# First edge pass (layer 0): scaled one-hots moved into a four-deep buffer, one coefficient moved to the vector engine, four PSUM pairs and a lag of three tiles

A Trainium2 kernel in raw Bass, reviewed for correctness before it was run.

## The reference

~~~python
import numpy as np
import jax
import jax.numpy as jnp
def _softmax(x, axis=-1):
    return jax.nn.softmax(x, axis=axis)
def _gelu(x):
    return jax.nn.gelu(x, approximate=True)
def _silu(x):
    return jax.nn.silu(x)
def _sigmoid(x):
    return jax.nn.sigmoid(x)
def _layernorm(x, axis=-1, eps=1e-05):
    m = jnp.mean(x, axis=axis, keepdims=True)
    v = jnp.var(x, axis=axis, keepdims=True)
    return (x - m) / jnp.sqrt(v + eps)
def _scatter_add(tgt, idx, src, axis=0):
    return tgt.at[idx].add(src)
def _segment_sum(src, seg, n):
    return jax.ops.segment_sum(src, seg, n)
kernel_name = 'mk_gnn_preln_d4_gnn_r32_e81887'
def setup_inputs(seed: int=0):
    np.random.seed(seed)
    _w = jnp.asarray
    def _rec_inputs():
        import jax
        import jax.numpy as jnp
        _gk = jax.random.key(seed)
        x = -0.0003713 + 1 * jax.random.normal(jax.random.fold_in(_gk, 1), (3125, 256), jnp.float32)
        _s = jax.random.randint(jax.random.fold_in(_gk, 2), (25000,), 0, 3125, jnp.int32)
        _d = jax.random.randint(jax.random.fold_in(_gk, 3), (25000,), 0, 3125, jnp.int32)
        _loop = jnp.arange(3125, dtype=jnp.int32)
        src = jnp.concatenate([_s, _d, _loop])
        dst = jnp.concatenate([_d, _s, _loop])
        _o = jnp.argsort(dst, stable=True)
        src = src[_o]
        dst = dst[_o]
        edge_attr_10 = jax.random.uniform(jax.random.fold_in(_gk, 12), (53125, 10), jnp.float32, 0.0, 1)
        edge_attr_4 = 0.00109026 + 0.999989 * jax.random.normal(jax.random.fold_in(_gk, 13), (53125, 4), jnp.float32)
        edge_weight = jax.random.uniform(jax.random.fold_in(_gk, 15), (53125,), jnp.float32, 0.0, 1)
        return (x, src, dst, edge_attr_10, edge_attr_4, edge_weight)
    x, src, dst, edge_attr_10, edge_attr_4, edge_weight = _rec_inputs()
    def _L0_gnn_setup():
        import jax, jax.numpy as jnp
        import numpy as np
        MUL = 64
        N_NODES = 50000
        N_EDGES = 25000
        NUM_NEIGHBORS = 16.0
        SILU_NORM = 1.679177
        key = jax.random.key(seed)
        ks = jax.random.split(key, 9)
        node_in = jax.random.normal(ks[0], (N_NODES, 4 * MUL), dtype=jnp.float32)
        edge_src = jax.random.randint(ks[1], (N_EDGES,), 0, N_NODES)
        edge_dst = jax.random.randint(ks[2], (N_EDGES,), 0, N_NODES)
        edge_attr = jax.random.normal(ks[3], (N_EDGES, 4), dtype=jnp.float32)
        edge_len_emb = jax.random.uniform(ks[4], (N_EDGES, 10), dtype=jnp.float32)
        w_00_0 = jax.random.normal(ks[5], (MUL, MUL), dtype=jnp.float32)
        w_11_0 = jax.random.normal(ks[6], (MUL, MUL), dtype=jnp.float32)
        w_01_1 = jax.random.normal(ks[7], (MUL, MUL), dtype=jnp.float32)
        w_10_1 = jax.random.normal(ks[8], (MUL, MUL), dtype=jnp.float32)
        kf = jax.random.split(jax.random.fold_in(key, 1), 2)
        fc_w1 = jax.random.normal(kf[0], (10, 64), dtype=jnp.float32)
        fc_w2 = jax.random.normal(kf[1], (64, 1), dtype=jnp.float32)
        return {'node_in': node_in, 'edge_attr': edge_attr, 'edge_len_emb': edge_len_emb, 'w_00_0': w_00_0, 'w_11_0': w_11_0, 'w_01_1': w_01_1, 'w_10_1': w_10_1, 'fc_w1': fc_w1, 'fc_w2': fc_w2, 'edge_src': edge_src, 'edge_dst': edge_dst}
    _L0_gnn_all = _L0_gnn_setup()
    _L0_gnn_in = {k: v for k, v in _L0_gnn_all.items() if k in ('w_00_0', 'w_11_0', 'w_01_1', 'w_10_1', 'fc_w1', 'fc_w2')}
    del _L0_gnn_all
    def _L1_gnn_setup():
        import jax, jax.numpy as jnp
        import numpy as np
        N_NODES = 512
        D_FEAT = 256
        N_EDGES = 8192
        HIDDEN = 512
        D_OUT = 256
        key = jax.random.key(seed)
        ks = jax.random.split(key, 5)
        x = jax.random.normal(ks[0], (N_NODES, D_FEAT), dtype=jnp.float32)
        W1 = jax.random.normal(ks[1], (2 * D_FEAT, HIDDEN), dtype=jnp.float32) * (1.0 / np.sqrt(2 * D_FEAT))
        b1 = jnp.zeros((HIDDEN,), dtype=jnp.float32)
        W2 = jax.random.normal(ks[2], (HIDDEN, D_OUT), dtype=jnp.float32) * (1.0 / np.sqrt(HIDDEN))
        b2 = jnp.zeros((D_OUT,), dtype=jnp.float32)
        nn_index = jax.random.randint(ks[3], (2, N_EDGES), 0, N_NODES, dtype=jnp.int64)
        return {'x': x, 'W1': W1, 'b1': b1, 'W2': W2, 'b2': b2, 'nn_index': nn_index, 'k': 16}
    _L1_gnn_all = _L1_gnn_setup()
    _L1_gnn_in = {k: v for k, v in _L1_gnn_all.items() if k in ('W1', 'b1', 'W2', 'b2')}
    del _L1_gnn_all
    def _L2_gnn_setup():
        import jax, jax.numpy as jnp
        import numpy as np
        N = 50000
        E = 25000
        IN = 256
        HEADS = 8
        C = 32
        OUT = HEADS * C
        NEG_SLOPE = 0.2
        LN_EPS = 1e-05
        def _gat_layer(x, src, dst, W, att_src, att_dst, bias, ln_gamma, ln_beta):
            n = x.shape[0]
            h = (x @ W).reshape(n, HEADS, C)
            a_src = jnp.sum(h * att_src[None], axis=-1)
            a_dst = jnp.sum(h * att_dst[None], axis=-1)
            e = a_src[src] + a_dst[dst]
            e = jnp.where(e > 0, e, NEG_SLOPE * e)
            emax = jax.lax.stop_gradient(jax.ops.segment_max(e, dst, num_segments=n))
            ex = jnp.exp(e - emax[dst])
            denom = jax.ops.segment_sum(ex, dst, num_segments=n)
            alpha = ex / denom[dst]
            msg = h[src] * alpha[:, :, None]
            out = jax.ops.segment_sum(msg, dst, num_segments=n).reshape(n, OUT) + bias
            mu = jnp.mean(out, axis=-1, keepdims=True)
            var = jnp.var(out, axis=-1, keepdims=True)
            out = (out - mu) * jax.lax.rsqrt(var + LN_EPS) * ln_gamma + ln_beta
            return jax.nn.relu(out)
        key = jax.random.key(seed)
        ks = jax.random.split(key, 6)
        x = jax.random.normal(ks[0], (N, IN), dtype=jnp.float32)
        edge_index = jax.random.randint(ks[1], (2, E), 0, N, dtype=jnp.int64)
        W = jax.random.normal(ks[2], (IN, OUT), dtype=jnp.float32) / np.sqrt(IN)
        att_src = jax.random.normal(ks[3], (HEADS, C), dtype=jnp.float32) / np.sqrt(C)
        att_dst = jax.random.normal(ks[4], (HEADS, C), dtype=jnp.float32) / np.sqrt(C)
        bias = jnp.zeros((OUT,), dtype=jnp.float32)
        ln_gamma = jnp.ones((OUT,), dtype=jnp.float32)
        ln_beta = jnp.zeros((OUT,), dtype=jnp.float32)
        return {'x': x, 'edge_index': edge_index, 'W': W, 'att_src': att_src, 'att_dst': att_dst, 'bias': bias, 'ln_gamma': ln_gamma, 'ln_beta': ln_beta}
    _L2_gnn_all = _L2_gnn_setup()
    _L2_gnn_in = {k: v for k, v in _L2_gnn_all.items() if k in ('W', 'att_src', 'att_dst', 'bias', 'ln_gamma', 'ln_beta')}
    del _L2_gnn_all
    def _L3_gnn_setup():
        import jax, jax.numpy as jnp
        import numpy as np
        N = 50000
        E = 25000
        D_IN, D_HID, D_OUT = (256, 512, 256)
        LN_EPS = 1e-05
        def _layer_norm(x, g, b):
            mu = jnp.mean(x, axis=-1, keepdims=True)
            var = jnp.mean(jnp.square(x - mu), axis=-1, keepdims=True)
            return (x - mu) * jax.lax.rsqrt(var + LN_EPS) * g + b
        key = jax.random.key(seed)
        ks = jax.random.split(key, 8)
        return {'v': jax.random.normal(ks[0], (N, D_IN), dtype=jnp.float32), 'edge_weight': jax.random.uniform(ks[1], (E,), dtype=jnp.float32), 'epsilon': jnp.zeros((1, 1), dtype=jnp.float32), 'w1': jax.random.normal(ks[2], (D_HID, D_IN), dtype=jnp.float32) * (1.0 / np.sqrt(D_IN)), 'b1': jnp.zeros((D_HID,), dtype=jnp.float32), 'g1': jnp.ones((D_HID,), dtype=jnp.float32), 'beta1': jnp.zeros((D_HID,), dtype=jnp.float32), 'w2': jax.random.normal(ks[3], (D_OUT, D_HID), dtype=jnp.float32) * (1.0 / np.sqrt(D_HID)), 'b2': jnp.zeros((D_OUT,), dtype=jnp.float32), 'g2': jnp.ones((D_OUT,), dtype=jnp.float32), 'beta2': jnp.zeros((D_OUT,), dtype=jnp.float32), 'src': jax.random.randint(ks[4], (E,), 0, N, dtype=jnp.int32), 'dst': jax.random.randint(ks[5], (E,), 0, N, dtype=jnp.int32)}
    _L3_gnn_all = _L3_gnn_setup()
    _L3_gnn_in = {k: v for k, v in _L3_gnn_all.items() if k in ('epsilon', 'w1', 'b1', 'g1', 'beta1', 'w2', 'b2', 'g2', 'beta2')}
    del _L3_gnn_all
    return {'x': x, 'src': src, 'dst': dst, 'edge_attr_10': edge_attr_10, 'edge_attr_4': edge_attr_4, 'edge_weight': edge_weight, 'L0_gnn_w_00_0': _L0_gnn_in['w_00_0'], 'L0_gnn_w_11_0': _L0_gnn_in['w_11_0'], 'L0_gnn_w_01_1': _L0_gnn_in['w_01_1'], 'L0_gnn_w_10_1': _L0_gnn_in['w_10_1'], 'L0_gnn_fc_w1': _L0_gnn_in['fc_w1'], 'L0_gnn_fc_w2': _L0_gnn_in['fc_w2'], 'L1_gnn_W1': _L1_gnn_in['W1'], 'L1_gnn_b1': _L1_gnn_in['b1'], 'L1_gnn_W2': _L1_gnn_in['W2'], 'L1_gnn_b2': _L1_gnn_in['b2'], 'L2_gnn_W': _L2_gnn_in['W'], 'L2_gnn_att_src': _L2_gnn_in['att_src'], 'L2_gnn_att_dst': _L2_gnn_in['att_dst'], 'L2_gnn_bias': _L2_gnn_in['bias'], 'L2_gnn_ln_gamma': _L2_gnn_in['ln_gamma'], 'L2_gnn_ln_beta': _L2_gnn_in['ln_beta'], 'L3_gnn_epsilon': _L3_gnn_in['epsilon'], 'L3_gnn_w1': _L3_gnn_in['w1'], 'L3_gnn_b1': _L3_gnn_in['b1'], 'L3_gnn_g1': _L3_gnn_in['g1'], 'L3_gnn_beta1': _L3_gnn_in['beta1'], 'L3_gnn_w2': _L3_gnn_in['w2'], 'L3_gnn_b2': _L3_gnn_in['b2'], 'L3_gnn_g2': _L3_gnn_in['g2'], 'L3_gnn_beta2': _L3_gnn_in['beta2']}
def reference(x, src, dst, edge_attr_10, edge_attr_4, edge_weight, L0_gnn_w_00_0, L0_gnn_w_11_0, L0_gnn_w_01_1, L0_gnn_w_10_1, L0_gnn_fc_w1, L0_gnn_fc_w2, L1_gnn_W1, L1_gnn_b1, L1_gnn_W2, L1_gnn_b2, L2_gnn_W, L2_gnn_att_src, L2_gnn_att_dst, L2_gnn_bias, L2_gnn_ln_gamma, L2_gnn_ln_beta, L3_gnn_epsilon, L3_gnn_w1, L3_gnn_b1, L3_gnn_g1, L3_gnn_beta1, L3_gnn_w2, L3_gnn_b2, L3_gnn_g2, L3_gnn_beta2):
    import jax
    import jax.numpy as jnp
    def _L0_gnn_ref(node_in, edge_attr, edge_len_emb, w_00_0, w_11_0, w_01_1, w_10_1, fc_w1, fc_w2, edge_src, edge_dst):
        import jax, jax.numpy as jnp
        import numpy as np
        MUL = 64
        N_NODES = 50000
        N_EDGES = 25000
        NUM_NEIGHBORS = 16.0
        SILU_NORM = 1.679177
        src = node_in[edge_src]
        s0 = src[:, :MUL]
        s1 = src[:, MUL:].reshape(-1, MUL, 3)
        a0 = edge_attr[:, 0:1]
        a1 = edge_attr[:, 1:4]
        alpha = np.float32(1.0 / np.sqrt(2.0 * MUL))
        inv_sqrt3 = np.float32(1.0 / np.sqrt(3.0))
        out0 = alpha * (jnp.einsum('ei,io->eo', s0 * a0, w_00_0) + inv_sqrt3 * jnp.einsum('eim,em,io->eo', s1, a1, w_11_0))
        out1 = alpha * (jnp.einsum('ei,io,em->eom', s0, w_01_1, a1) + jnp.einsum('eim,io->eom', s1 * a0[:, :, None], w_10_1))
        msg_ang = jnp.concatenate([out0, out1.reshape(-1, 3 * MUL)], axis=1)
        h = jax.nn.silu(edge_len_emb @ fc_w1 / np.float32(np.sqrt(10.0))) * np.float32(SILU_NORM)
        msg_rad = h @ fc_w2 / np.float32(np.sqrt(64.0))
        messages = msg_ang * msg_rad
        agg = jax.ops.segment_sum(messages, edge_dst, num_segments=node_in.shape[0])
        return agg / np.float32(np.sqrt(NUM_NEIGHBORS))
    def _L1_gnn_ref(x, W1, b1, W2, b2, nn_index, k):
        import jax, jax.numpy as jnp
        import numpy as np
        N_NODES = 512
        D_FEAT = 256
        N_EDGES = 8192
        HIDDEN = 512
        D_OUT = 256
        num_nodes = x.shape[0]
        src = nn_index[0]
        tgt = nn_index[1]
        x_i = x[tgt]
        x_j = x[src]
        feat = jnp.concatenate([x_i, x_j - x_i], axis=-1)
        h = jax.nn.relu(feat @ W1 + b1)
        msg = h @ W2 + b2
        out = jax.ops.segment_sum(msg, tgt, num_segments=num_nodes)
        deg = jax.ops.segment_sum(jnp.ones((msg.shape[0], 1), dtype=msg.dtype), tgt, num_segments=num_nodes)
        return out / (deg + 1e-08)
    def _L2_gnn_ref(x, edge_index, W, att_src, att_dst, bias, ln_gamma, ln_beta):
        import jax, jax.numpy as jnp
        import numpy as np
        N = 50000
        E = 25000
        IN = 256
        HEADS = 8
        C = 32
        OUT = HEADS * C
        NEG_SLOPE = 0.2
        LN_EPS = 1e-05
        def _gat_layer(x, src, dst, W, att_src, att_dst, bias, ln_gamma, ln_beta):
            n = x.shape[0]
            h = (x @ W).reshape(n, HEADS, C)
            a_src = jnp.sum(h * att_src[None], axis=-1)
            a_dst = jnp.sum(h * att_dst[None], axis=-1)
            e = a_src[src] + a_dst[dst]
            e = jnp.where(e > 0, e, NEG_SLOPE * e)
            emax = jax.lax.stop_gradient(jax.ops.segment_max(e, dst, num_segments=n))
            ex = jnp.exp(e - emax[dst])
            denom = jax.ops.segment_sum(ex, dst, num_segments=n)
            alpha = ex / denom[dst]
            msg = h[src] * alpha[:, :, None]
            out = jax.ops.segment_sum(msg, dst, num_segments=n).reshape(n, OUT) + bias
            mu = jnp.mean(out, axis=-1, keepdims=True)
            var = jnp.var(out, axis=-1, keepdims=True)
            out = (out - mu) * jax.lax.rsqrt(var + LN_EPS) * ln_gamma + ln_beta
            return jax.nn.relu(out)
        n = x.shape[0]
        loops = jnp.arange(n, dtype=edge_index.dtype)
        src = jnp.concatenate([edge_index[0], loops])
        dst = jnp.concatenate([edge_index[1], loops])
        return _gat_layer(x, src, dst, W, att_src, att_dst, bias, ln_gamma, ln_beta)
    def _L3_gnn_ref(v, edge_weight, epsilon, w1, b1, g1, beta1, w2, b2, g2, beta2, src, dst):
        import jax, jax.numpy as jnp
        import numpy as np
        N = 50000
        E = 25000
        D_IN, D_HID, D_OUT = (256, 512, 256)
        LN_EPS = 1e-05
        def _layer_norm(x, g, b):
            mu = jnp.mean(x, axis=-1, keepdims=True)
            var = jnp.mean(jnp.square(x - mu), axis=-1, keepdims=True)
            return (x - mu) * jax.lax.rsqrt(var + LN_EPS) * g + b
        msgs = v[src] * edge_weight[:, None]
        agg = jax.ops.segment_sum(msgs, dst, num_segments=v.shape[0])
        h = agg + epsilon * v
        h = jax.nn.relu(_layer_norm(h @ w1.T + b1, g1, beta1))
        h = jax.nn.relu(_layer_norm(h @ w2.T + b2, g2, beta2))
        return h
    edge_index = jnp.stack([src, dst])
    h = jnp.maximum(_layernorm(x, axis=-1), 0.0)
    x = x + _L0_gnn_ref(h, edge_attr_4, edge_attr_10, L0_gnn_w_00_0, L0_gnn_w_11_0, L0_gnn_w_01_1, L0_gnn_w_10_1, L0_gnn_fc_w1, L0_gnn_fc_w2, src, dst)
    h = jnp.maximum(_layernorm(x, axis=-1), 0.0)
    x = x + _L1_gnn_ref(h, L1_gnn_W1, L1_gnn_b1, L1_gnn_W2, L1_gnn_b2, edge_index, 16)
    h = jnp.maximum(_layernorm(x, axis=-1), 0.0)
    x = x + _L2_gnn_ref(h, edge_index, L2_gnn_W, L2_gnn_att_src, L2_gnn_att_dst, L2_gnn_bias, L2_gnn_ln_gamma, L2_gnn_ln_beta)
    h = jnp.maximum(_layernorm(x, axis=-1), 0.0)
    x = x + _L3_gnn_ref(h, edge_weight, L3_gnn_epsilon, L3_gnn_w1, L3_gnn_b1, L3_gnn_g1, L3_gnn_beta1, L3_gnn_w2, L3_gnn_b2, L3_gnn_g2, L3_gnn_beta2, src, dst)
    return x
_drawn_inputs = setup_inputs
def setup_inputs(seed=0):
    import zlib
    import numpy as np
    out = dict(_drawn_inputs(seed))
    spreads = {'L1_gnn_b1': (0.0, 0.1),
     'L1_gnn_b2': (0.0, 0.1),
     'L2_gnn_bias': (0.0, 0.1),
     'L2_gnn_ln_gamma': (1.0, 0.2),
     'L2_gnn_ln_beta': (0.0, 0.1),
     'L3_gnn_b1': (0.0, 0.8),
     'L3_gnn_g1': (1.0, 0.2),
     'L3_gnn_beta1': (0.0, 0.1),
     'L3_gnn_b2': (0.0, 0.1),
     'L3_gnn_g2': (1.0, 0.2),
     'L3_gnn_beta2': (0.0, 0.1)}
    factors = {'L2_gnn_att_dst': 2.76}
    for name, (base, spread) in spreads.items():
        noise = np.random.default_rng([zlib.crc32(name.encode()), seed]).standard_normal(out[name].shape)
        drawn = base * np.exp(spread * noise) if base else spread * noise
        out[name] = jnp.asarray(drawn.astype(out[name].dtype))
    for name, factor in factors.items():
        out[name] = (out[name] * factor).astype(out[name].dtype)
    return out
~~~

## The kernel before

This version passed the check below.

Parts that the change does not touch are left out, as marked.

~~~python
from contextlib import ExitStack
import numpy as np
import concourse.bass as bass
import concourse.mybir as mybir
F32 = mybir.dt.float32
I32 = mybir.dt.int32
ALU = mybir.AluOpType
ACT = mybir.ActivationFunctionType
AX = mybir.AxisListType
DVE_ONLY = (mybir.EngineType.DVE,)
PE_ONLY = (mybir.EngineType.PE,)
SP_ONLY = (mybir.EngineType.SP,)
P = 128
N, D = 3125, 256
E = 53125
NW = -(-N // P)
LAST = N - (NW - 1) * P
U = 8
NT = 440
assert NT % U == 0 and NT * P >= E + NW * (P - 1)
ER = 125
EC = E // ER
MUL = 64
HID = 512
HEADS, CH = 8, 32
RB, RS = 10, 12
EG = -(-EC // RS)
EB = 4
assert ER * EC == E and EG % EB == 0
REC = 7
SRC, DST, EWT, COEF = 0, 1, 2, 3
A0 = 5 * P
ACCW = A0 + 4
FAR = 1.0e6
BIG = 1.0e30
EPS = 1e-5
SLOPE = 0.2
C_RAD = float(np.float32(1.679177) / 8.0 / np.sqrt(2.0 * MUL) / 4.0)
def wait_at_least(eng, sem, value):
    if not isinstance(value, int) or value > 0:
        eng.wait_ge(sem, value)
def wait_alone(eng, sem, value, waited):
    if not isinstance(value, int) or value > 0:
        eng.wait_ge(sem, value)
        eng.sem_inc(waited, 1)
def over_tiles(eng, step):
    for u in range(U):
        step(u, u, 0)
    with eng.Fori(1, NT // U) as it:
        for u in range(U):
            step(it * U + u, u, it)
def over_bodies(eng, count, step):
    step(0)
    with eng.Fori(1, count) as it:
        step(it)
def over_windows(eng, step):
    step(0, 0, 0)
    step(1, 1, 0)
    with eng.Fori(1, NW // 2) as i:
        step(i * 2, 0, i)
        step(i * 2 + 1, 1, i)
    step(NW - 1, 0, NW // 2)
class Chain:
    def __init__(self, eng, sem, at=0):
        self.eng, self.sem, self.at = eng, sem, at
    def link(self, ins):
        ins.then_inc(self.sem, 1)
        self.at = self.at + 1
        self.eng.wait_ge(self.sem, self.at)
def one(ap):
    return ap.rearrange("p a f -> p (a f)")
def gnn_kernel(nc, x, src, dst, attr10, attr4, ew, w00, w11, w01, w10, fc1, fc2, W1, b1, W2, b2,
               gW, att_s, att_d, gbias, ggam, gbet, eps3, w1, b31, g1, be1, w2, b32, g2, be2, out):
    with ExitStack() as ctx:
        def sb(name, shape, dt=F32):
            return ctx.enter_context(nc.sbuf_tensor(name, shape, dt))
        def sem(name):
            return ctx.enter_context(nc.semaphore(name))
        rec_d = nc.dram_tensor("rec_d", (E + P, REC), F32, kind="Internal").ap()
        tab0 = nc.dram_tensor("tab0", (N, D), F32, kind="Internal").ap()
        tab1 = nc.dram_tensor("tab1", (N, HID), F32, kind="Internal").ap()
        tab2 = nc.dram_tensor("tab2", (N, D + HEADS), F32, kind="Internal").ap()
        tab2a = nc.dram_tensor("tab2a", (N, HEADS), F32, kind="Internal").ap()
        tab3 = nc.dram_tensor("tab3", (N, D), F32, kind="Internal").ap()
        xs = sb("xs", [P, NW, D])
        accf = sb("acc", [P, NW * HID + 8 * HID])
        acc0 = accf[:, 0:NW * ACCW].rearrange("p (w f) -> p w f", f=ACCW)
        acc = accf[:, 0:NW * HID].rearrange("p (w f) -> p w f", f=HID)
        wbig = accf[:, NW * HID:]
        big = sb("big", [P, NW * HID])
        ring = sb("ring", [P, U, HID])
        rec = sb("rec", [P, NT, REC])
        w128 = sb("w128", [P, NT])
        plan = sb("plan", [P, NT + 2 * U], I32)
        first = plan[0:1, 0:NT]
        win = plan[32:33, :]
        idx = sb("idx", [P, U], I32)
        dl = sb("dl", [P, U])
        co = sb("co", [P, U, 4])
        oh = sb("oh", [P, U, P])
        ohk = sb("ohk", [P, 2, 4, P])
        stage = sb("stage", [P, 2, ACCW])
        turned = sb("turned", [P, 2, A0])
        ident = sb("ident", [P, P])
        iota_n = sb("iota_n", [P, P])
        iota_i = sb("iota_i", [P, P], I32)
        ones = sb("ones", [P, P])
        st = sb("st", [P, NW, 6])
        mean = sb("mean", [P, NW])
        var = sb("var", [P, NW])
        rstd = sb("rstd", [P, NW])
        nbias = sb("nbias", [P, NW])
        tmpw = sb("tmpw", [P, NW])
        epsc = sb("epsc", [P, 1])
        wts = sb("wts", [P, 5 * D + 16])
        rows = ring[:, 2:5, :].rearrange("p u f -> p (u f)")
        ps = ctx.enter_context(nc.psum_tensor("ps", [P, 8, 512], F32))
        def by_window(table):
            return table[0:(NW - 1) * P, :].rearrange("(w p) f -> p w f", p=P)
        def store_rows(eng, table, w, rows_ap, s):
            if isinstance(w, int) and w == NW - 1:
                eng.dma_start(table[w * P:N, :], rows_ap[0:LAST, :]).then_inc(s, 16)
            else:
                eng.dma_start(table[bass.ds(w * P, P), :], rows_ap).then_inc(s, 16)
        a10 = big[0:ER, 0:EG * RS * RB]
        o = EG * RS * RB
        a4 = big[0:ER, o:o + EC * 4]; o += EC * 4
        ewn = big[0:ER, o:o + EC]; o += EC
        srci = big[0:ER, o:o + EC].bitcast(I32); o += EC
        dsti = big[0:ER, o:o + EC].bitcast(I32); o += EC
        recn = big[0:ER, o:o + EC * REC].rearrange("p (j c) -> p j c", c=REC); o += EC * REC
        assert o <= NW * HID
        o = 0
        dstf = accf[0:ER, o:o + EC]; o += EC
        junk = accf[0:ER, o:o + EC]; o += EC
        rad = accf[0:ER, o:o + EG * RS]; o += EG * RS
# ... lines 137 to 140 left out
        S = accf[:, o:o + NW + 1]; o += NW + 1
# ... lines 142 to 166 left out
        with nc.Block() as block:
# ... lines 168 to 192 left out
            def _(dve):
# ... lines 194 to 209 left out
                dve.wait_ge(s_p, 4)
                dve.tensor_copy(iota_n[:, :], iota_i[:, :])
                dve.tensor_copy(tile_f, tile_i).then_inc(s_dve, 1)
                dve.wait_ge(s_dve, 2)
# ... lines 214 to 223 left out
        with nc.Block() as block:
# ... lines 225 to 305 left out
            def _(act):
                def body(it):
                    for q in range(6):
                        act.wait_ge(s_h, it * 6 + q + 1)
                        v = ps[:, 1 + q, :].rearrange("p (b e) -> p b e", e=P)[:, :, 0:ER]
                        act.activation(hid[:, 512 * q:512 * (q + 1)].rearrange("p (b e) -> p b e", e=P)[:, :, 0:ER],
                                       v, ACT.Silu, scale=float(1.0 / np.sqrt(10.0))).then_inc(s_silu, 1)
                over_bodies(act, nB, body)
            @block.sync
# ... lines 315 to 341 left out
        def norm_root(act, k):
            act.wait_ge(s_var, k + 1)
            act.activation(var[:, :], var[:, :], ACT.Sqrt, bias=epsc[:, 0:1]).then_inc(s_sd, 1)
            act.wait_ge(s_ready, k + 1)
        hn = big[:, 0:NW * D].rearrange("p (w f) -> p w f", f=D)
        nm = 0
        s_h0 = sem("l0_rows"); s_t0 = sem("l0_table"); s_z0 = sem("l0_cleared")
        s_wl = sem("l0_weights_laid")
        with nc.Block() as block:
            @block.vector
            def _(dve):
                norm_stats(dve, nm, xs)
                def put(t, half, m, k, scale):
                    o_ = wB[MUL * half:MUL * (half + 1), t, :]
                    o_ = o_[:, 0:MUL] if m is None else o_[:, MUL:].rearrange("p (o m) -> p o m", m=3)[:, :, m]
                    return dve.tensor_scalar(o_, w0raw[MUL * half:MUL * (half + 1), 0, MUL * k:MUL * (k + 1)],
                                             scale, None, ALU.mult)
                put(0, 0, None, 0, 1.0)
                put(0, 1, 0, 3, 1.0)
# ... lines 361 to 368 left out
            def _(act):
                norm_root(act, nm)
                def step(w, u, i):
                    i = one(xs[:, bass.ds(w, 1), :])
                    o_ = one(hn[:, bass.ds(w, 1), :])
                    sc, bi = rstd[:, bass.ds(w, 1)], nbias[:, bass.ds(w, 1)]
                    act.activation(o_[:, 0:MUL], i[:, 0:MUL], ACT.Relu, bias=bi, scale=sc)
                    act.activation(o_[:, MUL:].rearrange("p (m o) -> p o m", m=3),
                                   i[:, MUL:].rearrange("p (o m) -> p o m", m=3),
                                   ACT.Relu, bias=bi, scale=sc).then_inc(s_h0, 1)
                over_windows(act, step)
            @block.gpsimd
# ... lines 381 to 383 left out
            @block.sync
            def _(sp):
                sp.wait_ge(s_h0, NW)
                sp.dma_start(by_window(tab0), hn[:, 0:NW - 1, :]).then_inc(s_t0, 16)
                sp.dma_start(tab0[(NW - 1) * P:N, :], hn[0:LAST, NW - 1, :]).then_inc(s_t0, 16)
                sp.wait_ge(s_t0, 32)
        s_g = [sem(f"gathered_{u}") for u in range(U)]
        s_idx = sem("sources")
        s_dl = sem("local_destinations")
        def gather_rows(pool, table, width, s_free, pas, s_rec=None):
            g0 = 16 * (NT // U) * pas
            def step(n, u, it):
                if u == 0 and s_rec is not None:
                    pool.wait_ge(s_rec, (it + 1) * (16 * U))
                if u % 4 == 0:
                    for k in range(4):
                        wait_at_least(pool, s_g[u + k], g0 + it * 16)
                    pool.tensor_copy(idx[:, u:u + 4], rec[:, bass.ds(n, 4), SRC]).then_inc(s_idx, 1)
                    wait_alone(pool, s_idx, pas * 2 * (NT // U) + it * 2 + u // 4 + 1, waited)
                wait_alone(pool, s_free, n + 1 - U, waited)
                pool.indirect_dma_start(ring[:, u, 0:width], None, table,
                                        bass.IndirectOffsetOnAxis(idx[:, u:u + 1], 0)).then_inc(s_g[u], 16)
            over_tiles(pool, step)
            for u in range(U):
                pool.wait_ge(s_g[u], g0 + 16 * (NT // U))
        def window_values(eng_only, n, lag):
            _, v = nc.values_load_multi_w_load_instructions(
                win[0:1, bass.ds(n + (U - lag), U)], engines=eng_only, min_val=0, max_val=NW - 1,
                skip_runtime_bounds_check_because="the plan clamps the window")
            return v
        def local_dst(dve, n, it, pas, s_oh, made):
            wait_at_least(dve, s_oh, made)
            dve.tensor_tensor(dl[:, :], rec[:, bass.ds(n, U), DST], w128[:, bass.ds(n, U)], ALU.subtract).then_inc(s_dl, 1)
            dve.wait_ge(s_dl, pas * (NT // U) + 1 + it)
        def sems(L, *names):
            return [sem(f"{L}_{k}") for k in names]
        s_rec, s_co, s_oh, s_ohk, s_mm, s_acc = sems(
            "e0", "records", "coef", "onehot", "scaled", "products", "added")
        pas = 0
        g0 = 16 * (NT // U) * pas
        with nc.Block() as block:
            @block.sync
            def _(sp):
                with sp.Fori(0, NT // U) as it:
                    _, v = nc.values_load_multi_w_load_instructions(
                        first[0:1, bass.ds(it * U, U)], engines=SP_ONLY, min_val=0, max_val=E,
                        skip_runtime_bounds_check_because="the plan clamps the first edge")
                    for u in range(U):
                        sp.dma_start(rec[:, bass.ds(it * U + u, 1), :].rearrange("p a f -> p (a f)"),
                                     rec_d[bass.ds(v[u], P), :]).then_inc(s_rec, 16)
                    wait_alone(sp, s_rec, (it + 1) * (16 * U), waited)
            @block.gpsimd
            def _(pool):
                gather_rows(pool, tab0, D, s_acc, pas, s_rec)
            @block.scalar
            def _(act):
                def step(n, u, it):
                    if u == 0:
                        act.wait_ge(s_rec, (it + 1) * (16 * U))
                        wait_at_least(act, s_ohk, n)
                        act.activation(co[:, :, :], rec[:, bass.ds(n, U), COEF:COEF + 4], ACT.Copy).then_inc(s_co, 1)
                        act.wait_ge(s_co, it + 1)
                    act.wait_ge(s_oh, n + 1)
                    wait_at_least(act, s_mm, n - 1)
                    for k in range(4):
                        last = act.activation(ohk[:, u % 2, k, :], oh[:, u, :], ACT.Copy, scale=co[:, u, k:k + 1])
                    last.then_inc(s_ohk, 1)
                over_tiles(act, step)
            @block.vector
            def _(dve):
                state = {}
                def add(m, u):
                    dve.wait_ge(s_mm, m + 1)
                    wait_at_least(dve, s_acc, m)
                    a = one(acc0[:, bass.ds(state["w"][(u + 1) % U], 1), 0:A0 + 1])
                    p = ps[:, 2 * (u % 2):2 * (u % 2) + 2, :].rearrange("p b f -> p (b f)")[:, 0:A0 + 1]
                    dve.tensor_tensor(a, a, p, ALU.add).then_inc(s_acc, 1)
                def step(n, u, it):
                    if u == 0:
                        dve.wait_ge(s_rec, (it + 1) * (16 * U))
                        local_dst(dve, n, it, pas, s_oh, n)
                        state["w"] = window_values(DVE_ONLY, n, 1)
                    wait_at_least(dve, s_mm, n + 1 - U)
                    dve.tensor_scalar(oh[:, u, :], iota_n[:, :], dl[:, u:u + 1], None, ALU.is_equal).then_inc(s_oh, 1)
                    if not isinstance(n, int) or n >= 1:
                        add(n - 1, (u - 1) % U)
                over_tiles(dve, step)
                state["w"] = window_values(DVE_ONLY, NT, 1)
                add(NT - 1, U - 1)
            @block.tensor
            def _(pe):
                def step(n, u, it):
                    pe.wait_ge(s_ohk, n + 1)
                    pe.wait_ge(s_g[u], g0 + 16 + it * 16)
                    wait_at_least(pe, s_acc, n - 1)
                    k, b = ohk[:, u % 2], 2 * (u % 2)
                    h = ring[:, u, 0:D]
                    h4 = h.rearrange("p (m o) -> p m o", m=4)
                    mm = nc.tensor.matmul
                    mm(ps[:, b, 0:D], k[:, 0, :], h, start=True, stop=True)
                    for m in range(1, 4):
                        o_ = ps[:, b, D + P * (m - 1):D + P * m] if m < 3 else ps[:, b + 1, 0:P]
                        mm(o_, k[:, m, :], h4[:, 0:m + 1:m, :], start=True, stop=True)
                    mm(ps[:, b + 1, P:P + 1], oh[:, u, :], ones[:, 0:1], start=True, stop=True).then_inc(s_mm, 1)
                over_tiles(pe, step)
        deg = sb("deg", [P, NW])
        s_cp, s_tp, s_tk, s_mm, s_x, s_deg = sems("p0", "sums_kept", "turned", "turned_kept", "products", "added", "degree")
        with nc.Block() as block:
            @block.scalar
            def _(act):
                def step(w, u, i):
                    wait_at_least(act, s_tp, w - 1)
                    act.activation(stage[:, u, 0:A0], one(acc0[:, bass.ds(w, 1), 0:A0]), ACT.Copy).then_inc(s_cp, 1)
                over_windows(act, step)
            @block.tensor
            def _(pe):
                def step(w, u, i):
                    pe.wait_ge(s_cp, w + 1)
                    wait_at_least(pe, s_tk, w - 1)
                    for t in range(5):
                        last = nc.tensor.transpose(ps[:, 2 * u + t // 4, P * (t % 4):P * (t % 4 + 1)],
                                                   stage[:, u, P * t:P * (t + 1)], ident[:, :])
                    last.then_inc(s_tp, 1)
                    pe.wait_ge(s_tk, w + 1)
                    wait_at_least(pe, s_x, w - 1)
                    for t in range(5):
                        last = nc.tensor.matmul(ps[:, 4 + u, 0:D], turned[:, u, P * t:P * (t + 1)], wB[:, t, :],
                                                start=(t == 0), stop=(t == 4))
                    last.then_inc(s_mm, 1)
                over_windows(pe, step)
            @block.vector
            def _(dve):
                dve.tensor_copy(deg[:, :], acc0[:, :, A0]).then_inc(s_deg, 1)
                def step(w, u, i):
                    dve.wait_ge(s_tp, w + 1)
                    wait_at_least(dve, s_mm, w - 1)
                    dve.tensor_copy(turned[:, u, :], ps[:, 2 * u:2 * u + 2, :].rearrange("p b f -> p (b f)")[:, 0:A0]).then_inc(s_tk, 1)
                    dve.wait_ge(s_mm, w + 1)
                    xw = one(xs[:, bass.ds(w, 1), :])
# ... lines 523 to 530 left out
        V = big[:, :].rearrange("p (w f) -> p w f", f=HID)
        rdeg = sb("rdeg", [P, NW])
        def bcast_row(ap, n):
            return ap.rearrange("(o f) -> o f", o=1).to_broadcast([P, n])
        def accumulate_clear(pool, s, width):
            pool.memset(acc[:, :, 0:width], 0.0).then_inc(s, 1)
            pool.wait_ge(s, 1)
        nm = 1
        s_w, s_wd, s_h, s_t, s_tk, s_mm, s_uk, s_vk, s_st, s_z = sems(
            "n1", "weights", "difference", "rows", "turned", "turned_kept", "products", "u_kept",
            "v_kept", "stored", "cleared")
        s_st = [s_st, sem("n1_stored_1")]
        with nc.Block() as block:
# ... lines 544 to 571 left out
            @block.scalar
            def _(act):
                norm_root(act, nm)
                def keep(w, u, i):
                    act.wait_ge(s_mm, w + 1)
                    wait_at_least(act, s_st[u], i * 16)
                    act.activation(ring[:, u, :], ps[:, 2 + u, :], ACT.Copy).then_inc(s_uk, 1)
                def step(w, u, i):
                    wait_at_least(act, s_t, w - 1)
                    act.activation(stage[:, u, 0:D], one(xs[:, bass.ds(w, 1), :]), ACT.Relu,
                                   bias=nbias[:, bass.ds(w, 1)], scale=rstd[:, bass.ds(w, 1)]).then_inc(s_h, 1)
                    if not isinstance(w, int) or w >= 1:
                        keep(w - 1, 1 - u, i - 1 + u)
                over_windows(act, step)
                keep(NW - 1, 0, NW // 2)
            @block.gpsimd
            def _(pool):
                accumulate_clear(pool, s_z, HID)
            @block.tensor
            def _(pe):
                pe.wait_ge(s_wd, 1)
                def step(w, u, i):
                    pe.wait_ge(s_h, w + 1)
                    wait_at_least(pe, s_tk, w - 1)
                    for k in range(2):
                        last = nc.tensor.transpose(ps[:, u, P * k:P * (k + 1)], stage[:, u, P * k:P * (k + 1)], ident[:, :])
                    last.then_inc(s_t, 1)
                    pe.wait_ge(s_tk, w + 1)
                    wait_at_least(pe, s_uk, w - 1)
                    wait_at_least(pe, s_vk, w - 1)
                    for b, weights in ((2, W1r[:, 2:4, :]), (4, Wd)):
                        for k in range(2):
                            last = nc.tensor.matmul(ps[:, b + u, :], turned[:, u, P * k:P * (k + 1)], weights[:, k, :],
                                                    start=(k == 0), stop=(k == 1))
                    last.then_inc(s_mm, 1)
                over_windows(pe, step)
        def lagged(n, lag):
            return not isinstance(n, int) or n >= lag
        s_oh, s_t, s_tk, s_x, s_za, s_z, s_q, s_acc = sems(
            "e1", "onehot", "turned", "turned_kept", "expanded", "hidden_sum", "hidden",
            "products", "added")
        pas = 1
        g0 = 16 * (NT // U) * pas
        with nc.Block() as block:
            @block.gpsimd
            def _(pool):
                gather_rows(pool, tab1, HID, s_za, pas)
            @block.scalar
            def _(act):
                def relu(m, u):
                    act.wait_ge(s_za, m + 1)
                    z = turned[:, u % 2, 0:HID]
                    act.activation(z, z, ACT.Relu).then_inc(s_z, 1)
                def step(n, u, it):
                    act.wait_ge(s_t, n + 1)
                    wait_at_least(act, s_x, n - 1)
                    act.activation(ohk[:, u % 2, 0, :], ps[:, u % 2, 0:P], ACT.Copy).then_inc(s_tk, 1)
                    if lagged(n, 1):
                        relu(n - 1, (u - 1) % U)
                over_tiles(act, step)
                relu(NT - 1, U - 1)
            @block.vector
            def _(dve):
                state = {}
                def hidden(m, u, it):
                    dve.wait_ge(s_x, m + 1)
                    dve.wait_ge(s_g[u], g0 + 16 + it * 16)
                    wait_at_least(dve, s_q, m - 1)
                    dve.tensor_tensor(turned[:, u % 2, 0:HID], ps[:, 2 + u % 2, :], ring[:, u, :], ALU.add).then_inc(s_za, 1)
                def add(m, u):
                    dve.wait_ge(s_q, m + 1)
                    wait_at_least(dve, s_acc, m)
                    a = one(acc[:, bass.ds(state["w"][(u + 3) % U], 1), 0:HID])
                    dve.tensor_tensor(a, a, ps[:, 4 + u % 2, :], ALU.add).then_inc(s_acc, 1)
                def step(n, u, it):
                    if u == 0:
                        local_dst(dve, n, it, pas, s_oh, n)
                        state["w"] = window_values(DVE_ONLY, n, 3)
                    wait_at_least(dve, s_q, n + 1 - U)
                    dve.tensor_scalar(oh[:, u, :], iota_n[:, :], dl[:, u:u + 1], None, ALU.is_equal).then_inc(s_oh, 1)
                    if lagged(n, 1):
                        hidden(n - 1, (u - 1) % U, it if u else it - 1)
                    if lagged(n, 3):
                        add(n - 3, (u - 3) % U)
                over_tiles(dve, step)
                hidden(NT - 1, U - 1, NT // U - 1)
                state["w"] = window_values(DVE_ONLY, NT, 3)
                for k in (3, 2, 1):
                    add(NT - k, U - k)
            @block.tensor
            def _(pe):
                state = {}
                def products(m, u):
                    pe.wait_ge(s_z, m + 1)
                    wait_at_least(pe, s_acc, m - 1)
                    nc.tensor.matmul(ps[:, 4 + u % 2, :], oh[:, u, :], turned[:, u % 2, 0:HID],
                                     start=True, stop=True).then_inc(s_q, 1)
                def step(n, u, it):
                    if u == 0:
                        state["w"] = window_values(PE_ONLY, n, 0)
                    pe.wait_ge(s_oh, n + 1)
                    wait_at_least(pe, s_tk, n - 1)
                    nc.tensor.transpose(ps[:, u % 2, 0:P], oh[:, u, :], ident[:, :]).then_inc(s_t, 1)
                    if lagged(n, 2):
                        products(n - 2, (u - 2) % U)
                    pe.wait_ge(s_tk, n + 1)
                    wait_at_least(pe, s_za, n - 1)
                    nc.tensor.matmul(ps[:, 2 + u % 2, :], ohk[:, u % 2, 0, :], one(V[:, bass.ds(state["w"][u], 1), :]),
                                     start=True, stop=True).then_inc(s_x, 1)
                over_tiles(pe, step)
                products(NT - 2, U - 2)
                products(NT - 1, U - 1)
        s_cp, s_tp, s_tk, s_mm, s_t1, s_x = sems("p1", "sums_kept", "turned", "turned_kept", "products", "biased", "added")
        s_w = sem("p1_rows")
        with nc.Block() as block:
# ... lines 687 to 691 left out
            def _(act):
                def step(w, u, i):
                    wait_at_least(act, s_tp, w - 1)
                    act.activation(stage[:, u, 0:HID], one(acc[:, bass.ds(w, 1), 0:HID]), ACT.Copy).then_inc(s_cp, 1)
                over_windows(act, step)
            @block.tensor
# ... lines 698 to 727 left out
        GA = D + 2 * HEADS
# ... lines 729 to 731 left out
        MA = sb("MA", [P, NW, 2 * HEADS])
# ... lines 733 to 738 left out
        with nc.Block() as block:
# ... lines 740 to 770 left out
            def _(act):
                norm_root(act, nm)
                def step(w, u, i):
                    wait_at_least(act, s_t, w - 1)
                    act.activation(stage[:, u, 0:D], one(xs[:, bass.ds(w, 1), :]), ACT.Relu,
                                   bias=nbias[:, bass.ds(w, 1)], scale=rstd[:, bass.ds(w, 1)]).then_inc(s_h, 1)
                over_windows(act, step)
            @block.gpsimd
# ... lines 779 to 796 left out
        TH = U * HEADS
# ... lines 798 to 813 left out
        with nc.Block() as block:
# ... lines 815 to 818 left out
            def _(act):
                def body(it):
                    for u in range(U):
                        act.wait_ge(s_g[u], g0 + 16 + it * 16)
                    wait_at_least(act, s_t, it)
                    act.activation(as8.rearrange("p (u h) -> p u h", u=U), ring[:, :, 0:HEADS], ACT.Copy).then_inc(s_as2, U)
                    act.wait_ge(s_as2, it * U + U)
                    act.sem_inc(s_as, 1)
                    act.wait_ge(s_t, it + 1)
                    wait_at_least(act, s_fl, it)
                    act.activation(stage[0:TH, 1, 0:2 * P], ps[0:TH, 0, 0:2 * P], ACT.Copy).then_inc(s_tk, 1)
                    act.wait_ge(s_ft, it + 1)
                    act.activation(fl.rearrange("p (u s h) -> p s u h", s=2, h=HEADS),
                                   ps[:, 1, 0:2 * TH].rearrange("p (s u h) -> p s u h", s=2, h=HEADS),
                                   ACT.Copy).then_inc(s_fk, 1)
                over_bodies(act, nI, body)
            @block.vector
            def _(dve):
# ... lines 837 to 839 left out
                def body(it):
                    local_dst(dve, it * U, it, pas, s_oh, it)
                    wait_at_least(dve, s_t, it)
                    dve.tensor_copy(dlx.rearrange("p (u h) -> p u h", u=U),
                                    dl[:, :].rearrange("p (u o) -> p u o", o=1).to_broadcast([P, U, HEADS])).then_inc(s_dx, 1)
                    wait_at_least(dve, s_mm, it)
                    for u in range(U):
                        last = dve.tensor_scalar(oh[:, u, :], iota_n[:, :], dl[:, u:u + 1], None, ALU.is_equal)
                    last.then_inc(s_oh, 1)
                    dve.wait_ge(s_tk, it + 1)
                    wait_at_least(dve, s_ft, it)
# ... lines 851 to 874 left out
            def _(pe):
                def body(it):
# ... lines 877 to 885 left out
                    pe.wait_ge(s_fk, it + 1)
                    pe.wait_ge(s_oh, it + 1)
                    wait_at_least(pe, s_m2, it)
                    for u in range(U):
# ... lines 890 to 893 left out
        GQ = D + HEADS
# ... lines 895 to 901 left out
        with nc.Block() as block:
# ... lines 903 to 906 left out
            def _(act):
# ... lines 908 to 911 left out
                def step(n, u, it):
                    act.wait_ge(s_t, n + 1)
                    wait_at_least(act, s_x, n - 1)
                    act.activation(ohk[:, u % 2, 0, :], ps[:, u % 2, 0:P], ACT.Copy).then_inc(s_tk, 1)
                    if lagged(n, 1):
                        weights(n - 1, (u - 1) % U)
# ... lines 918 to 920 left out
            def _(dve):
# ... lines 922 to 937 left out
                def add(m, u):
                    dve.wait_ge(s_q, m + 1)
                    wait_at_least(dve, s_acc, m)
                    a = one(acc[:, bass.ds(state["w"][(u + 4) % U], 1), 0:GQ])
                    dve.tensor_tensor(a, a, ps[:, 4 + u % 2, 0:GQ], ALU.add).then_inc(s_acc, 1)
                def step(n, u, it):
                    if u == 0:
                        local_dst(dve, n, it, pas, s_oh, n)
                        state["w"] = window_values(DVE_ONLY, n, 4)
                    wait_at_least(dve, s_q, n + 1 - U)
                    dve.tensor_scalar(oh[:, u, :], iota_n[:, :], dl[:, u:u + 1], None, ALU.is_equal).then_inc(s_oh, 1)
                    if lagged(n, 1):
                        exponent(n - 1, (u - 1) % U, it if u else it - 1)
# ... lines 951 to 962 left out
            def _(pe):
                state = {}
                def products(m, u):
                    pe.wait_ge(s_m, m + 1)
                    wait_at_least(pe, s_acc, m - 1)
                    nc.tensor.matmul(ps[:, 4 + u % 2, 0:GQ], oh[:, u, :], msg[:, u % 2, :], start=True, stop=True).then_inc(s_q, 1)
                def step(n, u, it):
                    if u == 0:
                        state["w"] = window_values(PE_ONLY, n, 0)
                    pe.wait_ge(s_oh, n + 1)
                    wait_at_least(pe, s_tk, n - 1)
                    nc.tensor.transpose(ps[:, u % 2, 0:P], oh[:, u, :], ident[:, :]).then_inc(s_t, 1)
                    if lagged(n, 3):
                        products(n - 3, (u - 3) % U)
                    pe.wait_ge(s_tk, n + 1)
                    wait_at_least(pe, s_e, n - 1)
                    nc.tensor.matmul(ps[:, 2 + u % 2, 0:2 * HEADS], ohk[:, u % 2, 0, :],
                                     one(MA[:, bass.ds(state["w"][u], 1), :]), start=True, stop=True).then_inc(s_x, 1)
                over_tiles(pe, step)
                for k in (3, 2, 1):
# ... lines 983 to 992 left out
        with nc.Block() as block:
# ... lines 994 to 999 left out
            def _(act):
# ... lines 1001 to 1003 left out
                with act.Fori(0, NW) as w:
                    ow = one(o2[:, bass.ds(w, 1), :])
                    act.activation(ow, ow, ACT.Identity, bias=nbias[:, bass.ds(w, 1)],
                                   scale=rstd[:, bass.ds(w, 1)]).then_inc(s_n, 1)
            @block.vector
            def _(dve):
# ... lines 1010 to 1035 left out
        with nc.Block() as block:
# ... lines 1037 to 1068 left out
            def _(act):
                norm_root(act, nm)
                with act.Fori(0, NW) as w:
                    act.activation(one(hn[:, bass.ds(w, 1), :]), one(xs[:, bass.ds(w, 1), :]), ACT.Relu,
                                   bias=nbias[:, bass.ds(w, 1)], scale=rstd[:, bass.ds(w, 1)]).then_inc(s_h, 1)
            @block.gpsimd
            def _(pool):
# ... lines 1076 to 1080 left out
        with nc.Block() as block:
# ... lines 1082 to 1085 left out
            def _(dve):
                state = {}
                def add(m, u):
                    dve.wait_ge(s_q, m + 1)
                    wait_at_least(dve, s_acc, m)
                    a = one(acc[:, bass.ds(state["w"][(u + 2) % U], 1), 0:D])
                    dve.tensor_tensor(a, a, ps[:, u % 2, 0:D], ALU.add).then_inc(s_acc, 1)
                def step(n, u, it):
                    if u == 0:
                        wait_at_least(dve, s_oh, n)
                        dve.tensor_copy(co[:, :, 0], rec[:, bass.ds(n, U), EWT])
                        local_dst(dve, n, it, pas, s_oh, n)
                        state["w"] = window_values(DVE_ONLY, n, 2)
                    wait_at_least(dve, s_q, n + 1 - U)
                    dve.tensor_scalar(oh[:, u, :], iota_n[:, :], dl[:, u:u + 1], co[:, u, 0:1],
                                      ALU.is_equal, ALU.mult).then_inc(s_oh, 1)
                    if lagged(n, 2):
                        add(n - 2, (u - 2) % U)
# ... lines 1104 to 1108 left out
            def _(pe):
                def step(n, u, it):
                    pe.wait_ge(s_oh, n + 1)
                    pe.wait_ge(s_g[u], g0 + 16 + it * 16)
                    wait_at_least(pe, s_acc, n - 1)
                    nc.tensor.matmul(ps[:, u % 2, 0:D], oh[:, u, :], ring[:, u, 0:D], start=True, stop=True).then_inc(s_q, 1)
                over_tiles(pe, step)
        y1 = acc[:, :, 0:HID]
        r0, r1, r2 = (rows[:, HID * k:HID * (k + 1)] for k in range(3))
        s_w, s_g0, s_t, s_tk, s_mm, s_y = sems("p3", "rows", "combined", "turned", "turned_kept", "products", "biased")
        with nc.Block() as block:
# ... lines 1120 to 1143 left out
            def _(act):
                def step(w, u, i):
                    act.wait_ge(s_t, w + 1)
                    wait_at_least(act, s_mm, w - 1)
                    act.activation(turned[:, u, 0:D], ps[:, u, 0:D], ACT.Copy).then_inc(s_tk, 1)
                over_windows(act, step)
                norm_root(act, 5)
# ... lines 1151 to 1169 left out
        with nc.Block() as block:
# ... lines 1171 to 1176 left out
            def _(act):
                def norm(w, u):
                    wait_at_least(act, s_t, w - 1)
                    act.activation(stage[:, u, 0:HID], one(y1[:, bass.ds(w, 1), :]), ACT.Identity,
                                   bias=nbias[:, bass.ds(w, 1)], scale=rstd[:, bass.ds(w, 1)]).then_inc(s_n, 1)
                def relu(w, u):
                    act.wait_ge(s_be, w + 1)
# ... lines 1184 to 1220 left out
            def _(pe):
                def turn(w, u):
# ... lines 1223 to 1226 left out
                    last.then_inc(s_t, 1)
                def products(w, u):
                    pe.wait_ge(s_tk, w + 1)
                    wait_at_least(pe, s_y, w - 1)
# ... lines 1231 to 1241 left out
        with nc.Block() as block:
            @block.scalar
            def _(act):
                with act.Fori(0, NW) as w:
                    yw = one(y2[:, bass.ds(w, 1), :])
                    act.activation(yw, yw, ACT.Identity, bias=nbias[:, bass.ds(w, 1)],
                                   scale=rstd[:, bass.ds(w, 1)]).then_inc(s_n, 1)
            @block.vector
            def _(dve):
# ... lines 1251 to 1267 left out
_INS = ["x", "src", "dst", "edge_attr_10", "edge_attr_4", "edge_weight",
# ... lines 1269 to 1273 left out
def kernel(**inputs):
# ... lines 1275 to 1278 left out
    for name in _INS:
        a = np.ascontiguousarray(inputs[name])
        arrays[f"in_{name}"] = a
        args.append(nc.dram_tensor(f"in_{name}", a.shape, mybir.dt.from_np(a.dtype), kind="ExternalInput").ap())
    out = nc.dram_tensor("out_x", (N, D), F32, kind="ExternalOutput").ap()
# ... lines 1284 to 1287 left out
~~~

## The change

The change deepens the pipeline of the layer-0 edge pass and balances its scalar and vector work. The vector engine now builds the one-hot scaled by coefficient 0 in one `tensor_scalar`, so the scalar engine makes three scaled copies per tile instead of four. The scaled one-hots rotate through four slots in the idle `big` buffer, and the products rotate through all eight PSUM banks as four pairs. The window add trails by three tiles, so the tensor engine need not wait for each add.

~~~diff
--- before.py
+++ after.py
@@ -59,8 +59,10 @@
     with eng.Fori(1, NW // 2) as i:
         step(i * 2, 0, i)
         step(i * 2 + 1, 1, i)
     step(NW - 1, 0, NW // 2)
+def lagged(n, lag):
+    return not isinstance(n, int) or n >= lag
 class Chain:
     def __init__(self, eng, sem, at=0):
         self.eng, self.sem, self.at = eng, sem, at
     def link(self, ins):
@@ -96,8 +98,9 @@
         win = plan[32:33, :]
         idx = sb("idx", [P, U], I32)
         dl = sb("dl", [P, U])
         co = sb("co", [P, U, 4])
+        c0t = sb("c0t", [P, U])
         oh = sb("oh", [P, U, P])
         ohk = sb("ohk", [P, 2, 4, P])
         stage = sb("stage", [P, 2, ACCW])
         turned = sb("turned", [P, 2, A0])
@@ -416,12 +419,13 @@
             dve.tensor_tensor(dl[:, :], rec[:, bass.ds(n, U), DST], w128[:, bass.ds(n, U)], ALU.subtract).then_inc(s_dl, 1)
             dve.wait_ge(s_dl, pas * (NT // U) + 1 + it)
         def sems(L, *names):
             return [sem(f"{L}_{k}") for k in names]
-        s_rec, s_co, s_oh, s_ohk, s_mm, s_acc = sems(
-            "e0", "records", "coef", "onehot", "scaled", "products", "added")
+        s_rec, s_co, s_c0, s_oh, s_o0, s_ohk, s_mm, s_acc = sems(
+            "e0", "records", "coef", "coef0", "onehot", "scaled0", "scaled", "products", "added")
         pas = 0
         g0 = 16 * (NT // U) * pas
+        ohc = big[:, 0:4 * 4 * P].rearrange("p (b k n) -> p b k n", b=4, k=4)
         with nc.Block() as block:
             @block.sync
             def _(sp):
                 with sp.Fori(0, NT // U) as it:
@@ -443,41 +447,48 @@
                         wait_at_least(act, s_ohk, n)
                         act.activation(co[:, :, :], rec[:, bass.ds(n, U), COEF:COEF + 4], ACT.Copy).then_inc(s_co, 1)
                         act.wait_ge(s_co, it + 1)
                     act.wait_ge(s_oh, n + 1)
-                    wait_at_least(act, s_mm, n - 1)
-                    for k in range(4):
-                        last = act.activation(ohk[:, u % 2, k, :], oh[:, u, :], ACT.Copy, scale=co[:, u, k:k + 1])
+                    wait_at_least(act, s_mm, n - 3)
+                    for k in range(1, 4):
+                        last = act.activation(ohc[:, u % 4, k, :], oh[:, u, :], ACT.Copy, scale=co[:, u, k:k + 1])
                     last.then_inc(s_ohk, 1)
                 over_tiles(act, step)
             @block.vector
             def _(dve):
                 state = {}
                 def add(m, u):
                     dve.wait_ge(s_mm, m + 1)
                     wait_at_least(dve, s_acc, m)
-                    a = one(acc0[:, bass.ds(state["w"][(u + 1) % U], 1), 0:A0 + 1])
-                    p = ps[:, 2 * (u % 2):2 * (u % 2) + 2, :].rearrange("p b f -> p (b f)")[:, 0:A0 + 1]
+                    a = one(acc0[:, bass.ds(state["w"][(u + 3) % U], 1), 0:A0 + 1])
+                    p = ps[:, 2 * (u % 4):2 * (u % 4) + 2, :].rearrange("p b f -> p (b f)")[:, 0:A0 + 1]
                     dve.tensor_tensor(a, a, p, ALU.add).then_inc(s_acc, 1)
                 def step(n, u, it):
                     if u == 0:
                         dve.wait_ge(s_rec, (it + 1) * (16 * U))
                         local_dst(dve, n, it, pas, s_oh, n)
-                        state["w"] = window_values(DVE_ONLY, n, 1)
-                    wait_at_least(dve, s_mm, n + 1 - U)
+                        wait_at_least(dve, s_o0, n)
+                        dve.tensor_copy(c0t[:, :], rec[:, bass.ds(n, U), COEF]).then_inc(s_c0, 1)
+                        dve.wait_ge(s_c0, it + 1)
+                        state["w"] = window_values(DVE_ONLY, n, 3)
+                    wait_at_least(dve, s_mm, n - 3)
                     dve.tensor_scalar(oh[:, u, :], iota_n[:, :], dl[:, u:u + 1], None, ALU.is_equal).then_inc(s_oh, 1)
-                    if not isinstance(n, int) or n >= 1:
-                        add(n - 1, (u - 1) % U)
+                    dve.tensor_scalar(ohc[:, u % 4, 0, :], iota_n[:, :], dl[:, u:u + 1], c0t[:, u:u + 1],
+                                      ALU.is_equal, ALU.mult).then_inc(s_o0, 1)
+                    if lagged(n, 3):
+                        add(n - 3, (u - 3) % U)
                 over_tiles(dve, step)
-                state["w"] = window_values(DVE_ONLY, NT, 1)
-                add(NT - 1, U - 1)
+                state["w"] = window_values(DVE_ONLY, NT, 3)
+                for k in (3, 2, 1):
+                    add(NT - k, U - k)
             @block.tensor
             def _(pe):
                 def step(n, u, it):
+                    pe.wait_ge(s_o0, n + 1)
                     pe.wait_ge(s_ohk, n + 1)
                     pe.wait_ge(s_g[u], g0 + 16 + it * 16)
-                    wait_at_least(pe, s_acc, n - 1)
-                    k, b = ohk[:, u % 2], 2 * (u % 2)
+                    wait_at_least(pe, s_acc, n - 3)
+                    k, b = ohc[:, u % 4], 2 * (u % 4)
                     h = ring[:, u, 0:D]
                     h4 = h.rearrange("p (m o) -> p m o", m=4)
                     mm = nc.tensor.matmul
                     mm(ps[:, b, 0:D], k[:, 0, :], h, start=True, stop=True)
@@ -604,10 +615,8 @@
                             last = nc.tensor.matmul(ps[:, b + u, :], turned[:, u, P * k:P * (k + 1)], weights[:, k, :],
                                                     start=(k == 0), stop=(k == 1))
                     last.then_inc(s_mm, 1)
                 over_windows(pe, step)
-        def lagged(n, lag):
-            return not isinstance(n, int) or n >= lag
         s_oh, s_t, s_tk, s_x, s_za, s_z, s_q, s_acc = sems(
             "e1", "onehot", "turned", "turned_kept", "expanded", "hidden_sum", "hidden",
             "products", "added")
         pas = 1
~~~

## The check

The check is the build for the chip, then a run in the instruction-level simulator with its race detector on. The run must end, and the outputs must be finite and agree with the reference within bounds. The ways it can end:

A. it passes
B. a data race: two accesses to the same memory (SBUF, PSUM or DRAM) that nothing orders, a PSUM bank conflict among them
C. a semaphore race: a wait that different increments can meet, or an increment or clear that is not ordered with a wait and can change what the wait sees
D. deadlock or hang: instructions wait on each other for ever, whether the build finds the cycle, the simulator stops, or the run times out
E. NaN or inf turns up in an output or on the way
F. wrong values: finite, but they differ from the reference by more than the check allows
G. a read of memory that was never written or still holds another tile's data, or an access out of bounds
H. the build refuses the kernel: no space, an operand or instruction that the hardware rules do not allow, or a check of the builder such as low-precision accumulation
I. the chip stops the program with an error

## The review, before the run

The risks below are in order; tile `n` uses slot `u = n % 8`.

**`dl` (least trusted).** `local_dst` rewrites all eight columns of `dl` at each `u == 0`. Its guard is `wait_at_least(dve, s_oh, made)` with `made = n`. In the old code the only readers of `dl` in this pass were the `oh` instructions, which increment `s_oh`, so that guard was complete.

There is now a second reader, issued after `oh`: `dve.tensor_scalar(ohc[:, u % 4, 0, :], iota_n[:, :], dl[:, u:u + 1], c0t[:, u:u + 1], ...)`. It increments `s_o0`.

Take n = 8. The vector engine issues `oh(7)` (s_oh = 8), then `ohc(7)`, which reads `dl[:, 7:8]`, then `add(4)`. It next waits for `s_rec` ≥ 256 and `s_oh` ≥ 8, and writes `dl[:, 0:8]`. `s_oh` = 8 shows only that `oh(7)` has finished. The other waits in between do not help:
- `add(4)` waits for `s_mm` ≥ 5, which reaches back only to tile 4.
- `add(4)` also waits for `s_acc` ≥ 4, which covers `add(3)`, issued before `ohc(7)`.

The wait that would cover it, `wait_at_least(dve, s_o0, n)`, stands after `local_dst`, so it protects only `c0t`. The read in `ohc(n-1)` and the write of `dl` are ordered by queue position alone, at each of the 54 later groups.

In-order execution would probably still give right numbers. The kernel elsewhere puts a semaphore on this same-engine pattern: `wait_at_least(act, s_ohk, n)` before `co`, and `wait_at_least(dve, s_oh, n)` before `co` in the last edge pass. The open question is whether the detector takes queue order as enough for a write after a read.

**`c0t`.** The rewrite waits for `s_o0` ≥ n, and the read waits for `s_c0` ≥ it + 1 with one increment per group. Safe.

**`ohc` slots.** Slot `u % 4` was last read by tile n-4. Both writers wait for `s_mm` ≥ n-3, so that product is done. PE waits for `s_o0` ≥ n+1 and `s_ohk` ≥ n+1. Vector and scalar write disjoint `k` planes. Safe.

**`big` under `ohc`.** Columns 0..2047 lie inside the old `hn`. Its stores to `tab0` end with `sp.wait_ge(s_t0, 32)` in the previous block. `V` is written only later. The definition of `wB` is not shown, but `wts` has the 5·D columns it needs. Safe on that reading.

**`oh`.** The rewrite of slot u waits for `s_mm` ≥ n-3, stronger than the old n-7. PE's wait on `s_ohk` puts the scalar reads before that product. Safe.

**PSUM.** Tile n uses banks 2(n%4) and the next, at most bank 7. PE waits for `s_acc` ≥ n-3, so `add(n-4)` has finished with the pair. `add(m)` waits for `s_mm` ≥ m+1. No bank is shared in flight. Each product starts and stops by itself, so accumulation bits do not matter.

**Windows and tail.** With lag 3, value j is the window of tile n0+j-3. `add` takes `(u+3)%U` of slot `(u-3)%U`, which is j = u. The tail adds NT-3, NT-2, NT-1 with values 0, 1, 2. The total is 440 adds.

**Progress.** Step n on DVE waits for product n-3 before its add. That product needs `s_acc` ≥ n-6, already reached at step n-3. The gather for tile n needs `s_acc` ≥ n-7, reached by step n-5. The self-waits are on earlier increments. No cycle.

**Operands and numerics.** Two fp32 pointer scalars with `is_equal, mult` are already used in the last edge pass. A one-hot times a coefficient gives the same value either way. `c0t` costs 32 bytes per partition against roughly 7 KB spare from the visible allocations. Two more semaphores should fit. `lagged` moves to module scope unchanged.

Chances: A 0.35, B 0.56, C 0.02, D 0.02, E 0.005, F 0.015, G 0.01, H 0.015, I 0.005.

Forecast: B

## The result

The version failed with a data race.

~~~text
RaceCondition: Single-core race (core 0)
WRITE(dl) without proper synchronization with prior op READ(dl) which is DVE instruction #163, but this WRITE is only synchronized with DVE instructions through #162.
Prior Instruction I-1131 : DVE TensorScalarPtr out=[dt.float32@big_set+1536:[[12800, 128], [1, 128]]] in=[dt.float32@iota_n_set:[[128, 128], [1, 128]], dt.float32@dl_set+7:[[8, 128], [1, 1]], dt.float32@c0t_set+7:[[8, 128], [1, 1]]] op0=AluOpType.is_equal reverse0=False op1=AluOpType.mult reverse1=False apply_transpose=False is_tensor_scalar_addr=False is_scalar_tensor_tensor=False is_tensor_tensor_scan=False negate_second_output=False  update:S[e0_scaled0]++1
Current Instruction I-1154 : DVE TensorTensor out=[dt.float32@dl_set:[[8, 128], [1, 8]]] in=[dt.float32@rec_set:R[DVE_tmp_1161][[3080, 128], [7, 8]], dt.float32@w128_set:R[DVE_tmp_1165][[440, 128], [1, 8]]] op=AluOpType.subtract  update:S[local_destinations]++1
~~~

## The repair

A later version passed the same check. Against the failing version:

~~~diff
--- before.py
+++ after.py
@@ -459,20 +459,20 @@
                 def add(m, u):
                     dve.wait_ge(s_mm, m + 1)
                     wait_at_least(dve, s_acc, m)
                     a = one(acc0[:, bass.ds(state["w"][(u + 3) % U], 1), 0:A0 + 1])
                     p = ps[:, 2 * (u % 4):2 * (u % 4) + 2, :].rearrange("p b f -> p (b f)")[:, 0:A0 + 1]
                     dve.tensor_tensor(a, a, p, ALU.add).then_inc(s_acc, 1)
                 def step(n, u, it):
                     if u == 0:
                         dve.wait_ge(s_rec, (it + 1) * (16 * U))
+                        wait_at_least(dve, s_o0, n)
                         local_dst(dve, n, it, pas, s_oh, n)
-                        wait_at_least(dve, s_o0, n)
                         dve.tensor_copy(c0t[:, :], rec[:, bass.ds(n, U), COEF]).then_inc(s_c0, 1)
                         dve.wait_ge(s_c0, it + 1)
                         state["w"] = window_values(DVE_ONLY, n, 3)
                     wait_at_least(dve, s_mm, n - 3)
                     dve.tensor_scalar(oh[:, u, :], iota_n[:, :], dl[:, u:u + 1], None, ALU.is_equal).then_inc(s_oh, 1)
                     dve.tensor_scalar(ohc[:, u % 4, 0, :], iota_n[:, :], dl[:, u:u + 1], c0t[:, u:u + 1],
                                       ALU.is_equal, ALU.mult).then_inc(s_o0, 1)
                     if lagged(n, 3):
                         add(n - 3, (u - 3) % U)
~~~

## Why

**The fault.** The change adds a second reader of `dl` and leaves the guard on rewriting `dl` as it was. `local_dst` opens with `wait_at_least(dve, s_oh, made)` and then writes all eight columns with `dve.tensor_tensor(dl[:, :], ...)`. The edge pass calls it as `local_dst(dve, n, it, pas, s_oh, n)`. Before the change, the only instruction in this pass that read `dl` was the plain one-hot, which increments `s_oh`, so `s_oh` at n covered every reader.

The new instruction `dve.tensor_scalar(ohc[:, u % 4, 0, :], iota_n[:, :], dl[:, u:u + 1], c0t[:, u:u + 1], ...)` comes directly after the plain one-hot and increments `s_o0`. Reaching n on `s_oh` proves that the plain one-hot of tile n-1 is done. It proves nothing about the scaled one issued after it.

**How the message arises.** The prior instruction reads `dl_set+7` and `c0t_set+7`, so u = 7. It writes `big_set+1536`, which is slot 7 % 4 = 3 with k = 0: 3 · 4 · 128 = 1536. It updates `e0_scaled0`, which is `s_o0`.

The current instruction writes all of `dl` and takes `rec` and `w128` at register offsets. It is therefore the `local_dst` of a loop trip, not of the unrolled first group.

The tool says the write is synchronized "only" through DVE #162 and that the read is #163. This matches the code order: the plain one-hot of u = 7, which `s_oh` covers, stands immediately before the scaled one.

The other waits in between reach less far. With n = 8, `add(4)` waits for `s_mm` at 5, which covers products through tile 4, and for `s_acc` at 4, which covers `add(3)`, issued before the scaled one-hot of tile 7. The `s_rec` wait concerns the record DMAs. The one wait that would cover the read, `wait_at_least(dve, s_o0, n)`, stands after `local_dst`, so it protects only `c0t`.

**The repair.** It moves that single line above `local_dst`. `s_o0` gains one per tile, so on entry to group n exactly n increments have been issued. A wait for n is met only when every earlier scaled one-hot has finished, the last one included. The rewrite of `dl` is now ordered after both of its readers: `s_oh` for one and `s_o0` for the other.

The same line still precedes the copy into `c0t`, so that guard is not lost. The wait depends only on instructions already ahead in the same queue, so it adds no cycle. At n = 0 the helper emits no wait.

This cures the missing order and does not merely quiet the report, because it puts a completion wait on the instruction the tool names ahead of the rewrite. The four `ohc` slots, the PSUM pairs, the lag of three and the move of `lagged` are unchanged in the passing version and have no part in the failure.

**Not settled.** The report does not print the trip or the value of n. Passing `s_o0` to `local_dst` instead of `s_oh` was not run, so it is open whether the `s_oh` wait is still needed beside the new one.

## On a chip

Harm on a chip is not shown and looks unlikely: `add` stands between the read of `dl` and its rewrite, and the queue is in order. The Trainium skill, in "VectorE: DVE Perf Modes", reports stale same-engine reads after writes when no semaphore separates two consecutive operations, and says one intervening operation removes them. It gives no measurement of a write overtaking an earlier read, so nothing here rules harm out.

## The review in hindsight

The review named the fault, the two instructions and the misplaced wait, and its forecast B was right. The deciding step was to list the readers of `dl` again after the change and to ask which semaphore each one increments. It then checked that `add(4)`'s waits on `s_mm` and `s_acc` stop short of `ohc(7)`.

It kept 0.35 on a pass because of "The open question is whether the detector takes queue order as enough for a write after a read." The closest evidence was the guard it was examining: in the old code, `local_dst` already waited on `s_oh`, a semaphore the vector engine itself increments, before rewriting something that, in this pass, only the vector engine's one-hots read. The review pointed to the guards on `co` as examples and did not use this one, which concerns the same buffer. That affects the confidence and not the finding.

## What to carry to other kernels

When a change adds a reader to a buffer that is rewritten in a loop, list all its readers again and check that the waits before the rewrite cover each of them, on every engine that reads it, the last in issue order included. A wait on one instruction's semaphore does not cover the instruction issued right after it, even on the same engine: the race detector here rejected queue order alone for a write after a read. When a new guard is added for a new buffer, check whether an older buffer with the same reader is rewritten above it.
